# A change to a kernel

A Trainium2 kernel in raw Bass. Each change is traced through the code before it is run; then its result is given, and at the end why.

## The inputs

The reference program's inputs, by name, type and shape:

~~~text
L0_attn_x: float32 [16, 256, 128]
L0_attn_gamma_in: float32 [128]
L0_attn_Wq: float32 [128, 1024]
L0_attn_Wk: float32 [128, 1024]
L0_attn_Wv: float32 [128, 1024]
L0_attn_gnn_w: float32 [2, 64, 64]
L0_attn_gnn_b: float32 [2, 64]
L0_attn_lin_w: float32 [64, 64]
L0_attn_lin_b: float32 [64]
L0_attn_Wo: float32 [1024, 128]
L0_attn_gamma_out: float32 [128]
L0_ffn_norm_weight: float32 [128]
L0_ffn_router_weight: float32 [8, 128]
L0_ffn_gate_up_weight: float32 [8, 704, 128]
L0_ffn_down_weight: float32 [8, 128, 352]
L0_ffn_residual_alpha: float32 []
~~~

## The kernel

This version passes the check below. Parts that the changes do not touch are left out, as marked.

~~~python
from contextlib import ExitStack
import concourse.bass as bass
from concourse import mybir
P = 128
BATCHES, TOKENS, DIM = 16, 256, 128
HEADS, DHEAD = 16, 64
PAIRS = HEADS // 2
TILES = TOKENS // P
HD = HEADS * DHEAD
ALL = BATCHES * TOKENS
EXPERTS, HID = 8, 352
SORTED = BATCHES - 2
# ... lines 13 to 16 left out
SIDE = TILES * CHOICES
ROOM = SORTED * TILES
STEPS = SORTED * SIDE + EXPERTS
# ... lines 20 to 22 left out
CLEAR = 8
CHUNKS = [(c, min(P, HID - c)) for c in range(0, HID, P)]
NC = len(CHUNKS)
# ... lines 26 to 35 left out
        self.sem, self.per = sem, per
    def wait(self, engine, turn, k):
        engine.wait_ge(self.sem, turn * self.per + k)
def build_program(nc, x, wq, wk, wv, wvT, gnn_w, gnn_b, lin_wT, lin_b, wo, gamma_in, gamma_out,
                  norm_w, routerT, guT, downT, alpha, slots, out):
    ctx = ExitStack()
    attn = ExitStack()
    def sb(name, shape, dt=f32, where=ctx):
        return where.enter_context(nc.sbuf_tensor(name, shape, dt))
    def sem(name):
        return ctx.enter_context(nc.semaphore(name))
    with ctx:
        bank = [ctx.enter_context(nc.psum_tensor(f"bank{i}", [P, 512], f32)) for i in range(8)]
        x_all = sb("x_all", [P, BATCHES * TILES, DIM])
        y_all = sb("y_all", [P, BATCHES * TILES, DIM])
        ident = sb("ident", [P, P])
        half = sb("half", [P, TILES])
# ... lines 53 to 58 stand in the diff
        gin = sb("gin", [P, 1])
        yb = sb("yb", [P, 1])
        yT = sb("yT", [P, TOKENS])
# ... lines 62 to 66 left out
        t4 = sb("t4", [P, TILES, DIM])
        z4 = sb("z4", [P, TILES, DIM])
        sq4 = sb("sq4", [P, TILES, DIM])
# ... lines 70 to 74 left out
        iot = sb("iot", [P, EXPERTS])
# ... lines 76 to 80 left out
        eq_bf = sb("eq_bf", [P, SIDE + 1, EXPERTS], bf16)
        zero = sb("zero", [P, CLEAR * DIM])
        comb = sb("comb", [P, BT, EXPERTS])
        before_bf = sb("before_bf", [P, P], bf16)
        ones_bf = sb("ones_bf", [P, P], bf16)
        first_row = sb("first_row", [P, EXPERTS])
        next_row = sb("next_row", [P, EXPERTS])
# ... lines 88 to 91 left out
        tile_from = sb("tile_from", [P, ROOM])
        step_no = sb("step_no", [P, STEPS])
        upto = sb("upto", [P, EXPERTS, EXPERTS])
# ... lines 95 to 108 left out
        def at(name, shape, dt=f32):
            return sb(name, shape, dt, attn)
        raw = at("raw", [P, 3, HD])
        wvt = at("wvt", [P, PAIRS, P])
        linT = at("linT", [P, P])
        maskf = at("maskf", [P, P])
        before_f = at("before_f", [P, P])
        w_hi = at("w_hi", [P, 2, HD], f32r)
        w_lo = at("w_lo", [P, 2, HD], f32r)
        v_hi = at("v_hi", [P, HD], f32r)
        v_lo = at("v_lo", [P, HD], f32r)
# ... lines 120 to 124 left out
        kT = at("kT", [P, 2, 2, TOKENS])
# ... lines 126 to 136 left out
        wo_sb = at("wo_sb", [P, PAIRS, P])
        gw = at("gw", [P, 2, P])
        gb = at("gb", [P, 2])
        cy_hi = at("cy_hi", [P, P], f32r)
        cy_lo = at("cy_lo", [P, P], f32r)
        lwo = at("lwo", [P, PAIRS, P])
        ident_bf = at("ident_bf", [P, P], bf16)
        mask = at("mask", [P, 2, P], bf16)
        idw = at("idw", [P, 2 * P])
# ... lines 146 to 160 left out
        dn = sb("dn", [P, EXPERTS, NC, DIM])
# ... lines 162 to 164 left out
        shT = sb("shT", [P, 2, NC, P])
        zt = sb("zt", [P, 2, BLOCK], f32r)
        zout = sb("zout", [P, UNROLL, DIM])
        got = sb("got", [P, UNROLL, CHOICES, DIM])
# ... lines 169 to 178 stand in the diff
        a_xt = Signal(sem("a_xt"), 1)
        d_xt = Signal(sem("d_xt"), 1)
# ... lines 181 to 188 left out
        p_deg = Signal(sem("p_deg"), PAIRS)
# ... lines 190 to 222 left out
        d_fin, w_out = sem("d_fin"), sem("w_out")
        def xt(t):
# ... lines 225 to 231 stand in the diff
        TABLES = 11
        LOGITS, PLACES = slice(0, TILES * EXPERTS), slice(0, (SIDE + 1) * EXPERTS)
# ... lines 234 to 237 left out
        def live(g, i):
            return not isinstance(g, int) or 0 <= step(g, i) < STEPS
# ... lines 240 to 243 left out
        block = ctx.enter_context(nc.Block())
        @block.sync
# ... lines 246 to 273 stand in the diff
                if e >= 2:
                    sp.wait_ge(k_gu, 2 * (e - 1))
                sp.dma_start(raw_gu[:, e % 2, :], guT[e]).then_inc(w_gu[e % 2], 16)
            def rows_of(regs, g):
                if isinstance(g, int) and not 0 <= g < GROUPS:
                    return None
                sp.load(regs, step_row[0:1, bass.ds(g * UNROLL, UNROLL)])
                return [sp.snap(r, min_val=0, max_val=SLOT_ROWS - P) for r in regs]
            def load(g, i, row):
                if live(g, i - UNROLL):
                    s_tz.wait(sp, step(g, i - UNROLL), 1)
                sp.dma_start(zin[:, i, :], slots[bass.ds(row, P), :]).then_inc(w_zin[i].sem, 16)
            def store(g, i, row):
                d_zout.wait(sp, step(g, i), 1)
                sp.dma_start(slots[bass.ds(row, P), :], zout[:, i, :]).then_inc(w_zout[i].sem, 16)
# ... lines 289 to 296 left out
            store_reg = [sp.alloc_register(f"store_row{i}") for i in range(UNROLL)]
            sp.wait_ge(d_tab, TABLES)
            for g in range(2):
                sorted_group(g)
            with sp.Fori(2, GROUPS) as g:
# ... lines 302 to 305 left out
            for t in range(0, ROOM, BT):
                sp.wait_ge(d_fin, 2 * (t + BT))
                sp.dma_start(ov[:, t:t + BT, :], x_all[:, t:t + BT, :]).then_inc(w_out, 16)
            sp.wait_ge(d_acc, EXPERTS)
            sp.dma_start(ov[:, ROOM:, :], acc[:, :, :]).then_inc(w_out, 16)
# ... lines 311 to 342 stand in the diff
            def graph(b, n):
                s = n % 3
                d_w.wait(pool, b, n + 1)
                nc.gpsimd.tensor_tensor(ea[:, s], ea[:, s],
                                        wgt[:, s, 0:2].unsqueeze(2).to_broadcast([P, 2, P]), ALU.mult)
                nc.gpsimd.tensor_tensor(eb[:, s], eb[:, s],
                                        wgt[:, s, 2:4].unsqueeze(2).to_broadcast([P, 2, 2 * P]),
                                        ALU.mult).then_inc(p_g.sem, 1)
                nc.gpsimd.tensor_tensor(deg[:, s], den[:, s, :].unsqueeze(2).to_broadcast([P, 4, DHEAD]),
                                        rs[:, s, :].unsqueeze(2).to_broadcast([P, 4, DHEAD]),
                                        ALU.mult).then_inc(p_deg.sem, 1)
            def token_power(p, i):
                d_st.wait(pool, p, POWERS[i])
                nc.gpsimd.tensor_tensor(rs4[:, :], ve4[:, :], half[:, :], ALU.pow).then_inc(p_st.sem, 1)
# ... lines 357 to 359 left out
            def phase2(b, before, after):
# ... lines 361 to 364 left out
                if before is not None:
                    token_power(before, 1)
                if after is not None:
                    deviation(after, 1, 7)
                if before is not None:
                    token_power(before, 2)
            def phase1(b, before):
                for n in range(PAIRS):
                    if before is not None and n == PAIRS - 3:
                        d_pl.wait(pool, before, 6)
                    graph(b, n)
                    if before is not None and n == PAIRS - 3:
                        scatter(before, 0)
                    if before is not None and n >= PAIRS - 3:
# ... lines 379 to 390 stand in the diff
            with pool.Fori(1, BATCHES - 1) as b:
                phase2(b, b - 1, b + 1)
# ... lines 393 to 398 left out
            for q in range(ROOM):
# ... lines 400 to 407 left out
        def _(pe):
            def product(o, st, mo, first, last, **more):
                nc_mm = nc.tensor.matmul
                return nc_mm(o, st, mo, start=first, stop=last, **more)
            def product3(o, st_hi, st_lo, mo_hi, mo_lo, first=True, last=True, **more):
# ... lines 413 to 430 stand in the diff
                    mm = nc.tensor.transpose(bank[6][:, xt(t)], xn[:, t, :], ident[:, :])
# ... lines 432 to 437 stand in the diff
                product3(bank[1 + c][:, :], xt_hi[:, xt(t)], xt_lo[:, xt(t)],
                         v_hi[:, cols], v_lo[:, cols]).then_inc(s_v.sem, 1)
            def queries_keys(b, n):
# ... lines 441 to 445 left out
                cols = slice(n * P, (n + 1) * P)
                product3(bank[0][:, 0:TOKENS], w_hi[:, 0, cols], w_lo[:, 0, cols], xt_hi[:, :], xt_lo[:, :])
                product3(bank[0][:, TOKENS:], w_hi[:, 1, cols], w_lo[:, 1, cols],
                         xt_hi[:, :], xt_lo[:, :]).then_inc(s_qk.sem, 1)
            def scores(b, n):
# ... lines 451 to 457 left out
                product(bank[1][:, 0:2 * P], q[:, xt(0)], k[:, :, xt(0)], False, True).then_inc(s_s.sem, 1)
# ... lines 459 to 464 left out
            def transposes(b, n):
# ... lines 466 to 474 left out
                for a in range(2):
                    mm = nc.tensor.transpose(bank[4][:, a * P:(a + 1) * P], eb[:, s, a, P:], ident[:, :])
                mm.then_inc(s_t.sem, 1)
            def mixed(o, left, n):
                for tile, moving, cols in ((0, gt0, slice(0, TOKENS)), (1, gt1, slice(P, TOKENS))):
                    for a in range(2):
                        rows = slice(a * DHEAD, (a + 1) * DHEAD)
                        mm = product(o[rows, cols], left(tile, a), moving[:, n, a, :], tile == 0,
                                     tile == 1, skip_group_check=True)
                return mm
            def differences(b, n):
# ... lines 486 to 491 left out
                for t in range(TILES):
                    mm = nc.tensor.transpose(bank[5][:, TOKENS + t * P:TOKENS + (t + 1) * P],
                                             vnat[:, t, n * P:(n + 1) * P], ident[:, :])
                mm.then_inc(s_d.sem, 1)
            def degrees(b, n):
                p_deg.wait(pe, b, n + 1)
                if n >= 1:
                    d_a.wait(pe, b, n)
                for t in range(TILES):
                    mm = nc.tensor.transpose(
                        bank[6][:, xt(t)],
                        deg[:, n % 3, 2 * t:2 * t + 2, :].rearrange("p a c -> p (a c)"), ident[:, :])
                mm.then_inc(s_deg.sem, 1)
            def output_natural(b):
                d_yT.wait(pe, b, 1)
                for t in range(TILES):
# ... lines 508 to 513 stand in the diff
                product(bank[n % 2][:, 0:TOKENS], gw[:, 0, :], gvT[:, n, :], True, True).then_inc(s_f1.sem, 1)
            def layer2_in(b, n):
                a_f1.wait(pe, b, n + 1)
                if n >= 2:
                    a_g1.wait(pe, b, n - 1)
                for t in range(TILES):
                    mm = product(bank[2 + n % 2][:, xt(t)], f1T[:, n % 4, xt(t)], gw[:, 1, :], True, True)
                mm.then_inc(s_g1.sem, 1)
            def layer2(b, n):
                a_g1.wait(pe, b, n + 1)
                if n >= 2:
                    d_z2.wait(pe, b, n - 1)
                mixed(bank[4 + n % 2][:, 0:TOKENS],
                      lambda t, a: g1[:, n % 2, t, a * DHEAD:(a + 1) * DHEAD], n).then_inc(s_h2.sem, 1)
# ... lines 528 to 533 stand in the diff
                product(bank[7][:, 0:TOKENS], lwo[:, n, :], f2T[:, n % 2, :], False, False)
            def output_attended(b, pairs):
                if pairs[0] == 0:
                    d_a.wait(pe, b, PAIRS)
                for n in pairs:
                    mm = product(bank[7][:, 0:TOKENS], wo_sb[:, n, :], aT[:, n, :], False, n == PAIRS - 1)
                if n == PAIRS - 1:
                    mm.then_inc(s_y.sem, 1)
            HALVES = (range(0, PAIRS // 2), range(PAIRS // 2, PAIRS))
            def phase1(b, before, tokens_of=None):
                for n in range(PAIRS + 2):
                    if n == PAIRS + 1:
                        layer1(b, 1)
                        if tokens_of is not None:
                            d_pl.wait(pe, tokens_of, 3)
                        output_start(b, before)
                    if n >= 2:
                        transposes(b, n - 2)
                    if n + 1 < PAIRS:
# ... lines 553 to 558 stand in the diff
                        if n == 2:
                            d_ch.wait(pe, tokens_of, 1)
                        if n == 4:
                            d_y.wait(pe, before, 1)
                            places(tokens_of)
                    if n == 0 and before is not None:
                        output_graph(before, PAIRS - 1)
                    if n <= 1 and before is not None:
# ... lines 567 to 601 left out
            def tokens_transposed(p, o):
                d_st.wait(pe, p, NORMED)
                for t in range(TILES):
                    mm = nc.tensor.transpose(o[:, xt(t)], z4[:, t, :], ident[:, :])
                mm.then_inc(s_zt.sem, 1)
            def logits(p, o):
                a_zt.wait(pe, p, 1)
                for t in range(TILES):
                    mm = product(o[:, t * EXPERTS:(t + 1) * EXPERTS], zT[:, xt(t)], rtT[:, :], True, True)
                mm.then_inc(s_lg.sem, 1)
            def places(p):
# ... lines 613 to 615 left out
                for c in range(SIDE):
                    mm = product(o[:, c + 1:, :], ones_bf[:, :],
                                 eq_bf[:, c:c + 1, :].to_broadcast([P, SIDE - c, EXPERTS]), False, c == SIDE - 1,
                                 skip_group_check=True)
                mm.then_inc(s_pre.sem, 1)
# ... lines 621 to 627 left out
            def slots_transposed(g, i):
# ... lines 629 to 632 left out
                nc.tensor.transpose(bank[4][:, 0:P], zin[:, s, :], ident[:, :]).then_inc(s_tz.sem, 1)
            def sorted_gate_up(g, i, expert):
# ... lines 635 to 643 left out
                for part in range(2):
                    mm = product3(bank[2 * part + i % 2][:, 0:HID], sz_hi[:, i % 2, :], sz_lo[:, i % 2, :],
                                  half_of(gu_hi, part), half_of(gu_lo, part))
                    if part == 0:
                        mm.then_inc(s_gu.sem, 1)
                mm.then_inc(s_gu.sem, 1)
            def hidden_transposed(g, i):
# ... lines 651 to 655 left out
                for c in range(NC):
                    mm = nc.tensor.transpose(bank[5 + i % 2][:, xt(c)], shid[:, i % 2, xt(c)], ident[:, :])
                mm.then_inc(s_ht.sem, 1)
            def sorted_down(g, i, expert):
# ... lines 660 to 665 left out
                for c in range(NC):
                    mm = product(bank[7][:, 0:DIM], shT[:, i % 2, c, :],
                                 dn[:, bass.ds(e, 1), c, :].rearrange("p o d -> p (o d)"), c == 0, c == NC - 1)
                mm.then_inc(s_down.sem, 1)
# ... lines 670 to 683 left out
            def kept_tokens(g, i):
                if isinstance(g, int):
# ... lines 686 to 695 left out
            def sorted_stage():
                d_z1.wait(pe, BATCHES - 1, PAIRS)
                a_g1.wait(pe, BATCHES - 1, PAIRS)
# ... lines 699 to 704 stand in the diff
                    sorted_group(g)
                expert = {i - UNROLL: e for i, e in sorted_group(GROUPS - 1).items()}
# ... lines 707 to 709 left out
            def gate_up(i):
                e, c = i // NC, i % NC
                at_, n = CHUNKS[c]
                for part, o, done in ((0, bank[i % 2], s_gt), (1, bank[2 + i % 2], s_up)):
                    cols = slice(part * HID + at_, part * HID + at_ + n)
                    if part == 0 and i >= 2:
                        pe.wait_ge(a_sg, i - 1)
                    if part == 1 and i >= 2:
# ... lines 718 to 720 left out
            def down(e):
                pe.wait_ge(d_h, (e + 1) * NC)
                if e >= 2:
                    pe.wait_ge(d_acc, e - 1)
                for t in range(BT):
                    for c, (_, n) in enumerate(CHUNKS):
                        mm = product(bank[4 + e % 2][:, xt(t)], hT[0:n, e % 2, c, xt(t)], dn[0:n, e, c, :],
                                     c == 0, c == NC - 1)
                mm.then_inc(s_dn, 1)
            def every_expert():
                pe.wait_ge(d_zt, 2 * KEPT)
                d_hid.wait(pe, STEPS, 0)
                for i in range(EXPERTS * NC):
                    gate_up(i)
                    if i == 0:
                        a_ht.wait(pe, STEPS, 0)
                        pe.wait_ge(d_comb, KEPT)
# ... lines 738 to 749 stand in the diff
            with pe.Fori(1, BATCHES - 1) as b:
                phase2(b, b - 1, b + 1)
# ... lines 752 to 759 left out
            sorted_stage()
            every_expert()
        @block.scalar
# ... lines 763 to 774 stand in the diff
                    s_f1.wait(act, earlier, PAIRS)
                copy(xt_hi[:, :], bank[6][:, 0:TOKENS], scale=gin[:, :]).then_inc(a_xt.sem, 1)
            def values(b, c):
                s_v.wait(act, b, c + 1)
                t, h = c // 2, c % 2
# ... lines 780 to 785 stand in the diff
                    done = copy(kT[rows, n % 2, a, :], bank[0][rows, TOKENS:], scale=SCALE)
                done.then_inc(a_qk.sem, 1)
# ... lines 788 to 796 left out
            def graph(b, n):
                s_t.wait(act, b, n + 1)
                copy(gt0[:, n, :, :], bank[3][:, :].rearrange("p (a i) -> p a i", a=2))
                copy(gt1[:, n, :, :], bank[4][:, 0:2 * P].rearrange("p (a i) -> p a i", a=2)).then_inc(a_gt.sem, 1)
            def differences(b, n):
                s_d.wait(act, b, n + 1)
                copy(gvT[:, n, :], bank[5][:, 0:TOKENS])
                copy(vT[:, n, :], bank[5][:, TOKENS:]).then_inc(a_d.sem, 1)
# ... lines 805 to 808 left out
            def layer2_in(b, n):
                s_g1.wait(act, b, n + 1)
                copy(g1[:, n % 2, :, :],
# ... lines 812 to 816 left out
            def phase1(b, tokens_of=None):
                for n in range(PAIRS + 2):
                    if n >= 2:
                        graph(b, n - 2)
                    if n + 1 < PAIRS:
                        queries_keys(b, n + 1)
# ... lines 823 to 828 stand in the diff
                        differences(b, n - 2)
                    if tokens_of is not None and n == 2:
                        shares_ratio(tokens_of)
            def phase2(b, before, after):
                layer2_in(b, 0)
                for n in range(2, PAIRS + 2):
# ... lines 835 to 838 left out
                    if n == 8 and after is not None:
                        x_high(after, b)
                    if after is not None and n == 9:
# ... lines 842 to 848 left out
            def tokens_transposed(p, o):
                s_zt.wait(act, p, 1)
                copy(zT[:, :], o[:, 0:TOKENS], scale=normw[:, :]).then_inc(a_zt.sem, 1)
# ... lines 852 to 854 left out
            def slots_high(g, i):
# ... lines 856 to 860 left out
                copy(sz_hi[:, i % 2, :], bank[4][:, 0:P], scale=normw[:, :]).then_inc(a_zh.sem, 1)
# ... lines 862 to 868 left out
            def hidden_transposed(g, i):
# ... lines 870 to 874 left out
                copy(shT[:, i % 2, :, :],
                     bank[5 + i % 2][:, 0:NC * P].rearrange("p (c n) -> p c n", c=NC)).then_inc(a_ht.sem, 1)
# ... lines 877 to 894 left out
            def every_expert():
                for i in range(EXPERTS * NC):
                    n = CHUNKS[i % NC][1]
                    act.wait_ge(s_gt, i + 1)
# ... lines 899 to 907 stand in the diff
                values(0, c)
            phase1(0)
# ... lines 910 to 916 left out
            shares_ratio(BATCHES - 1)
            every_expert()
# ... lines 919 to 949 stand in the diff
            def stats(b, src, step):
                for t in range(TILES):
                    done = V.bn_stats(stat[:, t, :], src(t))
# ... lines 953 to 960 left out
            def normalise(b, step, power, o, src):
# ... lines 962 to 968 left out
            def norm_step(b, i):
                if i == 0:
                    stats(b, x_tile(b), 0)
                if i == 1:
                    aggregate(b, 1)
                if i == 2:
                    normalise(b, 3, 1, xh, x_tile(b))
                if i == 3:
                    wait_ahead(d_ln, b, 4)
                    stats(b, lambda t: xh[:, t, :], 4)
                if i == 4:
                    aggregate(b, 5)
                if i == 5:
                    normalise(b, 7, 2, xn, lambda t: xh[:, t, :])
            def x_low(b):
                a_xt.wait(dve, b, 1)
                V.scalar_tensor_tensor(xt_lo[:, :], bank[6][:, 0:TOKENS], gin[:, :],
                                       xt_hi[:, :].bitcast(f32), ALU.mult, ALU.subtract).then_inc(d_xt.sem, 1)
# ... lines 987 to 1006 left out
            def difference(b, n):
                a_d.wait(dve, b, n + 1)
                V.tensor_tensor(dT[:, :], gvT[:, n, :], vT[:, n, :], ALU.subtract).then_inc(d_d.sem, 1)
# ... lines 1010 to 1013 left out
            def output_bias(b):
                s_y.wait(dve, b, 1)
                V.tensor_scalar(yT[:, :], bank[7][:, 0:TOKENS], yb[:, :], None, ALU.add).then_inc(d_yT.sem, 1)
# ... lines 1017 to 1020 left out
            def phase1(b, before, tokens_of=None):
                for n in range(PAIRS + 2):
# ... lines 1023 to 1026 left out
                    if n < PAIRS:
                        maxima(b, n, 0)
                    if n >= 3:
# ... lines 1030 to 1035 stand in the diff
                        output_kept(before)
                    if tokens_of is not None:
                        routing(tokens_of, n)
                    if n >= PAIRS:
                        layer1_out(b, n - PAIRS)
                        if before is not None:
# ... lines 1042 to 1067 left out
            def split_gate_up(e):
# ... lines 1069 to 1071 left out
                V.tensor_tensor(gu_lo[:, e, :], raw_gu[:, e % 2, :], gu_hi[:, e, :].bitcast(f32),
                                ALU.subtract).then_inc(k_gu, 1)
# ... lines 1074 to 1083 left out
            def norm_tokens(p, step):
# ... lines 1085 to 1134 left out
                elif step == 9:
                    s = Steps(d_st, p, 11)
                    for t in range(TILES):
                        last = V.scalar_tensor_tensor(sq4[:, t, :], t4[:, t, :], 1.0, t4[:, t, :], ALU.mult,
# ... lines 1139 to 1151 left out
            def choose(p, part, o=None):
# ... lines 1153 to 1162 left out
                elif part == 1:
# ... lines 1164 to 1170 left out
                    for r in range(CHOICES):
                        last = V.tensor_tensor(eq[:, r, :, :], iot[:, :].unsqueeze(1).to_broadcast([P, TILES, EXPERTS]),
# ... lines 1173 to 1213 left out
            def step_table(i):
# ... lines 1215 to 1246 left out
                if i == 5:
                    dve.wait_ge(d_tab, 10)
                    V.tensor_tensor(step_f[:, 1, :], step_f[:, 1, :], step_no[:, :], ALU.add).then_inc(k_row, 1)
                    dve.wait_ge(k_row, 1)
                    then(V.tensor_scalar(step_row[:, :], step_f[:, 1, :], float(P), None, ALU.mult))
            def slots_low(g, i):
# ... lines 1253 to 1255 left out
                V.scalar_tensor_tensor(sz_lo[:, i % 2, :], bank[4][:, 0:P], normw[:, :],
                                       sz_hi[:, i % 2, :].bitcast(f32), ALU.mult, ALU.subtract).then_inc(d_zlo.sem, 1)
# ... lines 1258 to 1266 left out
            def slots_out(g, i):
# ... lines 1268 to 1273 left out
                V.tensor_copy(zout[:, s, :], bank[7][:, 0:DIM]).then_inc(d_zout.sem, 1)
            def kept_split(p):
                m = p - SORTED
                cols = slice(m * TOKENS, (m + 1) * TOKENS)
                a_zt.wait(dve, p, 1)
                V.tensor_copy(zt[:, 0, cols], zT[:, :]).then_inc(d_zt, 1)
                dve.wait_ge(d_zt, 2 * m + 1)
                V.tensor_tensor(zt[:, 1, cols], zT[:, :], zt[:, 0, cols].bitcast(f32), ALU.subtract).then_inc(d_zt, 1)
            def kept_weights(p):
                m = p - SORTED
                d_ch.wait(dve, p, d_ch.per)
                for r in range(CHOICES):
                    last = V.tensor_tensor(eq[:, r, :, :], eq[:, r, :, :],
# ... lines 1287 to 1343 left out
            def add_expert(e):
# ... lines 1345 to 1347 left out
                for t in range(BT):
                    src = x_all[:, ROOM + t, :] if e == 0 else acc[:, t, :]
                    last = V.scalar_tensor_tensor(acc[:, t, :], bank[4 + e % 2][:, xt(t)], comb[:, t, e:e + 1], src,
# ... lines 1351 to 1360 left out
            def every_expert():
                q = 0
                for i in range(EXPERTS * NC):
                    hidden(i)
                    if i % NC == 1 and i > NC:
                        add_expert(i // NC - 1)
                    if i >= 3:
                        finish(q)
                        q += 1
                add_expert(EXPERTS - 1)
# ... lines 1371 to 1381 stand in the diff
            with dve.Fori(1, BATCHES - 2) as b:
                phase2(b, b - 1, b + 1)
# ... lines 1384 to 1389 left out
def kernel(**inputs):
# ... lines 1391 to 1394 left out
    given = dict(
        x=a["attn_x"].reshape(ALL, DIM), wq=a["attn_Wq"], wk=a["attn_Wk"], wv=a["attn_Wv"],
        wvT=a["attn_Wv"].T, gnn_w=a["attn_gnn_w"], gnn_b=a["attn_gnn_b"], lin_wT=a["attn_lin_w"].T,
        lin_b=a["attn_lin_b"].reshape(DHEAD, 1), wo=a["attn_Wo"], gamma_in=a["attn_gamma_in"].reshape(DIM, 1),
        gamma_out=a["attn_gamma_out"].reshape(1, DIM), norm_w=a["ffn_norm_weight"].reshape(DIM, 1),
        routerT=a["ffn_router_weight"].T, guT=a["ffn_gate_up_weight"].transpose(0, 2, 1),
# ... lines 1401 to 1409 left out
~~~

## The check

Each version is built for the chip and then run in the instruction-level simulator with its race detector on. The run must end, and the outputs must be finite and agree with the reference within bounds. A version can fail by a data race, a semaphore race, a deadlock, NaN or inf, wrong values, a read of memory that it has not written, or a refusal by the build. The simulator fills memory that was never written with NaN and refuses most reads of bytes that still belong to an earlier tile.

## Change 1, to the kernel above

~~~diff
--- before.py
+++ after.py
@@ -53,6 +53,7 @@
         gout = sb("gout", [P, DIM])
         normw = sb("normw", [P, 1])
         hold = sb("hold", [P, 1])
+        warm = sb("warm", [P, 1])
         rtT = sb("rtT", [P, EXPERTS])
         alph = sb("alph", [P, 1])
         lb = sb("lb", [P, 1])
@@ -169,10 +170,14 @@
         hT = sb("hT", [P, 2, NC, BLOCK])
         sg = sb("sg", [P, 2, BLOCK])
         acc = sb("acc", [P, BT, DIM])
-        w_x0, w_x, w_w, w_small = sem("w_x0"), sem("w_x"), sem("w_w"), sem("w_small")
+        w_x0, w_x, w_small, w_fold = sem("w_x0"), sem("w_x"), sem("w_small"), sem("w_fold")
+        w_gin, w_raw = sem("w_gin"), [sem(f"w_raw{i}") for i in range(3)]
         w_gu = [sem(f"w_gu{i}") for i in range(2)]
         w_dn = sem("w_dn")
-        k_pool, k_dve, k_pe, k_act = sem("k_pool"), sem("k_dve"), sem("k_pe"), sem("k_act")
+        k_pads, k_half, k_ident, k_kt, k_idw = sem("k_pads"), sem("k_half"), sem("k_ident"), sem("k_kt"), sem("k_idw")
+        k_consts, k_shape, k_dn0 = sem("k_consts"), sem("k_shape"), sem("k_dn0")
+        k_high, k_low, k_vlow, k_casts = sem("k_high"), sem("k_low"), sem("k_vlow"), sem("k_casts")
+        k_fold, k_kept, k_cy, k_alph = sem("k_fold"), sem("k_kept"), sem("k_cy"), sem("k_alph")
         d_ln = Signal(sem("d_ln"), 8)
         p_ln = Signal(sem("p_ln"), 2)
         s_xt = Signal(sem("s_xt"), 1)
@@ -225,7 +230,8 @@
             return slice(t * P, (t + 1) * P)
         def tokens(b):
             return bass.ds(b * TILES, TILES)
-        SMALL_ALL = 17 * 16
+        SMALL_ALL = 12 * 16
+        FOLD_ALL = 6 * 16
         POWERS = (3, 9, 13)
         NORMED = 14
         GAP, ONE_HOT = 3, 7
@@ -246,28 +252,35 @@
         def _(sp):
             xv = x.rearrange("(t p) d -> p t d", p=P)
             sp.dma_start(x_all[:, 0:TILES, :], xv[:, 0:TILES, :]).then_inc(w_x0, 16)
-            for dst, src in ((gin[:, :], gamma_in), (normw[:, :], norm_w), (rtT[:, :], routerT),
-                             (gout[:, :], gamma_out.to_broadcast([P, DIM])),
-                             (alph[:, :], alpha.to_broadcast([P, 1]))):
-                sp.dma_start(dst, src).then_inc(w_small, 16)
-            for n, w in enumerate((wq, wk, wv)):
-                sp.dma_start(raw[:, n, :], w).then_inc(w_w, 16)
-            sp.dma_start(wvt[:, :, :], wvT.rearrange("(g p) d -> p g d", p=P)).then_inc(w_w, 16)
-            sp.dma_start(wo_sb[:, :, :], wo.rearrange("(g p) d -> p g d", p=P)).then_inc(w_w, 16)
-            sp.wait_ge(k_pool, 1)
+            sp.dma_start(raw[:, 0, :], wq).then_inc(w_raw[0], 16)
+            sp.dma_start(raw[:, 1, :], wk).then_inc(w_raw[1], 16)
+            sp.dma_start(gin[:, :], gamma_in).then_inc(w_gin, 16)
+            sp.dma_start(raw[:, 2, :], wv).then_inc(w_raw[2], 16)
+            sp.dma_start(wo_sb[:, :, :], wo.rearrange("(g p) d -> p g d", p=P)).then_inc(w_fold, 16)
+            sp.dma_start(wvt[:, :, :], wvT.rearrange("(g p) d -> p g d", p=P)).then_inc(w_fold, 16)
+            sp.wait_ge(k_pads, 1)
+            for h in range(2):
+                at_ = slice(h * DHEAD, (h + 1) * DHEAD)
+                sp.dma_start(linT[at_, at_], lin_wT).then_inc(w_fold, 16)
+                sp.dma_start(lb[at_, :], lin_b).then_inc(w_fold, 16)
             for h in range(2):
                 at_ = slice(h * DHEAD, (h + 1) * DHEAD)
                 for l in range(2):
                     sp.dma_start(gw[at_, l, at_], gnn_w[l]).then_inc(w_small, 16)
                     sp.dma_start(gb[at_, l:l + 1], gnn_b[l:l + 1, :].rearrange("o d -> d o")).then_inc(w_small, 16)
-                sp.dma_start(linT[at_, at_], lin_wT).then_inc(w_small, 16)
-                sp.dma_start(lb[at_, :], lin_b).then_inc(w_small, 16)
+            for dst, src in ((normw[:, :], norm_w), (rtT[:, :], routerT),
+                             (gout[:, :], gamma_out.to_broadcast([P, DIM])),
+                             (alph[:, :], alpha.to_broadcast([P, 1]))):
+                sp.dma_start(dst, src).then_inc(w_small, 16)
             sp.dma_start(x_all[:, TILES:, :], xv[:, TILES:, :]).then_inc(w_x, 16)
-            sp.wait_ge(k_pool, 3)
+            sp.wait_ge(k_consts, 1)
             for r in range(0, SLOT_ROWS, CLEAR * P):
                 sp.dma_start(slots[r:r + CLEAR * P, :].rearrange("(p r) d -> p (r d)", p=P),
                              zero[:, :]).then_inc(w_clear, 16)
-            sp.wait_ge(k_dve, 5)
+            sp.wait_ge(k_low, 2)
+            sp.wait_ge(k_vlow, 2)
+            sp.wait_ge(k_casts, 2)
+            sp.wait_ge(k_fold, 3)
             for c, (at_, n) in enumerate(CHUNKS):
                 sp.dma_start(dn[0:n, :, c, :], downT[:, at_:at_ + n, :].rearrange("e p d -> p e d")).then_inc(w_dn, 16)
             for e in range(EXPERTS):
@@ -311,32 +324,42 @@
             sp.wait_ge(w_out, 16 * (ROOM // BT + 1))
         @block.gpsimd
         def _(pool):
+            nc.gpsimd.memset(half[:, :], -0.5).then_inc(k_half, 1)
             nc.gpsimd.memset(gw[:, :, :], 0.0)
-            nc.gpsimd.memset(linT[:, :], 0.0).then_inc(k_pool, 1)
-            nc.gpsimd.memset(half[:, :], -0.5)
-            nc.gpsimd.memset(zero[:, :], 0.0)
-            nc.gpsimd.memset(before_f[:, :], 1.0)
-            nc.gpsimd.memset(upto[:, :, :], 1.0)
-            nc.gpsimd.memset(ones_bf[:, :], 1.0)
-            nc.gpsimd.memset(eq_bf[:, :, :], 0.0)
+            nc.gpsimd.memset(linT[:, :], 0.0).then_inc(k_pads, 1)
             nc.gpsimd.memset(ident[:, :], 0.0)
-            nc.gpsimd.memset(idw[:, :], 0.0)
             nc.gpsimd.memset(maskf[:, :], 0.0)
-            nc.gpsimd.memset(kT[:, :, :, :], 0.0).then_inc(k_pool, 1)
-            pool.wait_ge(k_pool, 2)
-            for m in (ident[:, :], idw[:, P:2 * P]):
-                nc.gpsimd.affine_select(out=m, in_=m, compare_op=ALU.not_equal, fill=1.0,
-                                        base=0, pattern=[[-1, P]], channel_multiplier=1)
+            nc.gpsimd.memset(idw[:, :], 0.0).then_inc(k_shape, 1)
+            pool.wait_ge(k_shape, 1)
+            nc.gpsimd.affine_select(out=ident[:, :], in_=ident[:, :], compare_op=ALU.not_equal, fill=1.0,
+                                    base=0, pattern=[[-1, P]], channel_multiplier=1)
             nc.gpsimd.affine_select(out=maskf[:, :], in_=maskf[:, :], compare_op=ALU.is_ge, fill=MASKED,
-                                    base=0, pattern=[[-1, P]], channel_multiplier=1)
-            nc.gpsimd.affine_select(out=before_f[:, :], in_=before_f[:, :], compare_op=ALU.is_gt, fill=0.0,
-                                    base=0, pattern=[[1, P]], channel_multiplier=-1)
-            nc.gpsimd.affine_select(out=upto[:, :, :], in_=upto[:, :, :], compare_op=ALU.is_ge, fill=0.0,
-                                    base=0, pattern=[[1, EXPERTS], [-1, EXPERTS]], channel_multiplier=0)
-            for o, by in ((iot, 1), (first_row, ROOM * P), (next_row, ROOM * P), (tile_from, P), (step_no, 1)):
-                done = nc.gpsimd.iota(o[:, :], pattern=[[by, o.shape[1]]], base=0, channel_multiplier=0,
-                                      allow_small_or_imprecise_dtypes=True)
-            done.then_inc(k_pool, 1)
+                                    base=0, pattern=[[-1, P]], channel_multiplier=1).then_inc(k_ident, 1)
+            def more_constants():
+                nc.gpsimd.affine_select(out=idw[:, P:2 * P], in_=idw[:, P:2 * P], compare_op=ALU.not_equal, fill=1.0,
+                                        base=0, pattern=[[-1, P]], channel_multiplier=1).then_inc(k_idw, 1)
+                nc.gpsimd.memset(kT[:, :, :, :], 0.0).then_inc(k_kt, 1)
+            def low_values():
+                pool.wait_ge(k_high, 3)
+                for h in range(2):
+                    cols = slice(h * 512, (h + 1) * 512)
+                    nc.gpsimd.tensor_tensor(v_lo[:, cols], raw[:, 2, cols], v_hi[:, cols].bitcast(f32),
+                                            ALU.subtract).then_inc(k_vlow, 1)
+            def late_constants():
+                nc.gpsimd.memset(zero[:, :], 0.0)
+                nc.gpsimd.memset(before_f[:, :], 1.0)
+                nc.gpsimd.memset(upto[:, :, :], 1.0)
+                nc.gpsimd.memset(ones_bf[:, :], 1.0)
+                nc.gpsimd.memset(eq_bf[:, :, :], 0.0).then_inc(k_shape, 1)
+                pool.wait_ge(k_shape, 2)
+                nc.gpsimd.affine_select(out=before_f[:, :], in_=before_f[:, :], compare_op=ALU.is_gt, fill=0.0,
+                                        base=0, pattern=[[1, P]], channel_multiplier=-1)
+                nc.gpsimd.affine_select(out=upto[:, :, :], in_=upto[:, :, :], compare_op=ALU.is_ge, fill=0.0,
+                                        base=0, pattern=[[1, EXPERTS], [-1, EXPERTS]], channel_multiplier=0)
+                for o, by in ((iot, 1), (first_row, ROOM * P), (next_row, ROOM * P), (tile_from, P), (step_no, 1)):
+                    done = nc.gpsimd.iota(o[:, :], pattern=[[by, o.shape[1]]], base=0, channel_multiplier=0,
+                                          allow_small_or_imprecise_dtypes=True)
+                done.then_inc(k_consts, 1)
             def deviation(b, step, d_step):
                 d_ln.wait(pool, b, d_step)
                 nc.gpsimd.tensor_tensor(rstd[:, :], ve[:, :], half[:, 0:TILES], ALU.pow).then_inc(p_ln.sem, 1)
@@ -379,12 +402,20 @@
                         scatter(before, n - (PAIRS - 4))
                 if before is not None:
                     z_free.wait(pool, before, z_free.per)
+            pool.wait_ge(k_half, 1)
             deviation(0, 0, 3)
+            more_constants()
             deviation(0, 1, 7)
-            pool.wait_ge(k_dve, 5)
-            nc.gpsimd.memset(dn[CHUNKS[-1][1]:P, :, NC - 1, :], 0.0).then_inc(k_pool, 1)
-            pool.wait_ge(k_pool, 4)
+            low_values()
+            late_constants()
             phase1(0, None)
+            p_deg.wait(pool, 0, PAIRS)
+            pool.wait_ge(k_low, 2)
+            pool.wait_ge(k_vlow, 2)
+            pool.wait_ge(k_casts, 2)
+            pool.wait_ge(k_fold, 3)
+            nc.gpsimd.memset(dn[CHUNKS[-1][1]:P, :, NC - 1, :], 0.0).then_inc(k_dn0, 1)
+            pool.wait_ge(k_dn0, 1)
             phase2(0, None, 1)
             phase1(1, None)
             pool.wait_ge(w_clear, 16 * (SLOT_ROWS // (CLEAR * P)))
@@ -413,18 +444,21 @@
                 product(o, st_hi, mo_lo, first, False, **more)
                 product(o, st_lo, mo_hi, False, False, **more)
                 return product(o, st_hi, mo_hi, False, last, **more)
-            def prepare_weights():
-                pe.wait_ge(k_pool, 3)
-                pe.wait_ge(w_w, 5 * 16)
-                pe.wait_ge(w_small, SMALL_ALL)
+            def folded_lin(part):
+                if part == 0:
+                    pe.wait_ge(w_fold, FOLD_ALL)
+                else:
+                    pe.wait_ge(k_kept, 1)
+                for g in range(4 * part, 4 * part + 4):
+                    mm = product(bank[7][:, (g % 4) * P:(g % 4 + 1) * P], linT[:, :], wo_sb[:, g, :], True, True)
+                mm.then_inc(k_fold, 1)
+            def folded_rest():
+                pe.wait_ge(k_kept, 2)
                 for g in range(PAIRS):
-                    mm = product(bank[2 + g // 4][:, (g % 4) * P:(g % 4 + 1) * P], linT[:, :], wo_sb[:, g, :], True, True)
-                mm.then_inc(k_pe, 1)
+                    product(bank[7][:, 0:P], wvt[:, g, :], wo_sb[:, g, :], g == 0, g == PAIRS - 1)
                 for g in range(PAIRS):
-                    mm = product(bank[4][:, 0:P], wvt[:, g, :], wo_sb[:, g, :], g == 0, g == PAIRS - 1)
-                for g in range(PAIRS):
-                    mm = product(bank[5][:, 0:1], wo_sb[:, g, :], lb[:, :], g == 0, g == PAIRS - 1)
-                mm.then_inc(k_pe, 1)
+                    mm = product(bank[7][:, P:P + 1], wo_sb[:, g, :], lb[:, :], g == 0, g == PAIRS - 1)
+                mm.then_inc(k_fold, 1)
             def x_transposed(b):
                 d_ln.wait(pe, b, 8)
                 for t in range(TILES):
@@ -432,6 +466,8 @@
                 mm.then_inc(s_xt.sem, 1)
             def values(b, c, earlier):
                 t, h = c // 2, c % 2
+                if earlier is None and c == 0:
+                    pe.wait_ge(k_vlow, 2)
                 if earlier is not None:
                     (d_z1, a_g1, a_g1, d_z2)[c].wait(pe, earlier, (PAIRS, PAIRS - 1, PAIRS, PAIRS - 1)[c])
                 cols = slice(h * 512, (h + 1) * 512)
@@ -508,6 +544,8 @@
                     mm = nc.tensor.transpose(bank[7][:, xt(t)], yT[:, xt(t)], ident[:, :])
                 mm.then_inc(s_yn.sem, 1)
             def layer1(b, n):
+                if isinstance(b, int) and b == 0 and n == 0:
+                    pe.wait_ge(w_small, SMALL_ALL)
                 a_d.wait(pe, b, n + 1)
                 if n >= 2:
                     d_z1.wait(pe, b, n - 1)
@@ -528,6 +566,8 @@
             def output_start(b, before):
                 if before is not None:
                     d_y.wait(pe, before, 1)
+                else:
+                    pe.wait_ge(k_cy, 2)
                 product3(bank[7][:, 0:TOKENS], cy_hi[:, :], cy_lo[:, :], xt_hi[:, :], xt_lo[:, :], last=False)
             def output_graph(b, n):
                 a_f2.wait(pe, b, n + 1)
@@ -553,6 +593,11 @@
                         queries_keys(b, n + 1)
                     if n < PAIRS:
                         scores(b, n)
+                    if before is None:
+                        if n in (2, 3):
+                            folded_lin(n - 2)
+                        if n == 4:
+                            folded_rest()
                     if tokens_of is not None:
                         if n == 1:
                             logits(tokens_of, bank[6])
@@ -699,6 +744,7 @@
                 d_z2.wait(pe, BATCHES - 1, PAIRS)
                 pe.wait_ge(k_gu, 2 * EXPERTS)
                 pe.wait_ge(w_dn, 16 * NC)
+                pe.wait_ge(k_dn0, 1)
                 for g in range(2):
                     sorted_group(g)
                 with pe.Fori(2, GROUPS - 1) as g:
@@ -738,12 +784,13 @@
                     if i % NC == 0 and i > 0:
                         down(i // NC - 1)
                 down(EXPERTS - 1)
-            prepare_weights()
+            pe.wait_ge(k_ident, 1)
             x_transposed(0)
-            pe.wait_ge(k_dve, 5)
+            pe.wait_ge(k_low, 2)
             queries_keys(0, 0)
             for c in range(4):
                 values(0, c, None)
+            pe.wait_ge(k_casts, 1)
             phase1(0, None)
             phase2(0, None, 1)
             phase1(1, 0)
@@ -763,12 +810,14 @@
         def _(act):
             def copy(o, i, **more):
                 return nc.scalar.activation(o, i, ACT.Copy, **more)
-            def prepare_weights():
-                act.wait_ge(k_pe, 1)
-                copy(lwo[:, 0:4, :], bank[2][:, :].rearrange("p (g n) -> p g n", g=4))
-                copy(lwo[:, 4:8, :], bank[3][:, :].rearrange("p (g n) -> p g n", g=4))
-                act.wait_ge(k_pe, 2)
-                copy(yb[:, :], bank[5][:, 0:1]).then_inc(k_act, 1)
+            def high_weights():
+                for n, o in ((0, w_hi[:, 0, :]), (1, w_hi[:, 1, :]), (2, v_hi[:, :])):
+                    act.wait_ge(w_raw[n], 16)
+                    copy(o, raw[:, n, :]).then_inc(k_high, 1)
+            def folded_lin(part):
+                act.wait_ge(k_fold, part + 1)
+                copy(lwo[:, 4 * part:4 * part + 4, :],
+                     bank[7][:, :].rearrange("p (g n) -> p g n", g=4)).then_inc(k_kept, 1)
             def x_high(b, earlier):
                 s_xt.wait(act, b, 1)
                 if earlier is not None:
@@ -780,6 +829,8 @@
                 copy(vnat[:, t, h * 512:(h + 1) * 512], bank[1 + c][:, :]).then_inc(a_v.sem, 1)
             def queries_keys(b, n):
                 s_qk.wait(act, b, n + 1)
+                if isinstance(b, int) and b == 0 and n == 0:
+                    act.wait_ge(k_kt, 1)
                 copy(qT[:, n % 2, :], bank[0][:, 0:TOKENS])
                 for a in range(2):
                     rows = slice(a * DHEAD, (a + 1) * DHEAD)
@@ -823,6 +874,11 @@
                     if n < PAIRS:
                         exps(b, n, 0)
                         exps(b, n, 1)
+                    if isinstance(b, int) and b == 0:
+                        if n in (2, 3):
+                            folded_lin(n - 2)
+                    if isinstance(b, int) and b == 0 and n == PAIRS:
+                        act.wait_ge(w_small, SMALL_ALL)
                     if n >= PAIRS:
                         gelu1(b, n - PAIRS)
                     if n >= 2:
@@ -899,9 +955,10 @@
                     if i >= 2:
                         act.wait_ge(d_h, i - 1)
                     nc.scalar.activation(sg[0:n, i % 2, :], bank[i % 2][0:n, :], ACT.Silu).then_inc(a_sg, 1)
-            act.wait_ge(w_small, SMALL_ALL)
-            act.wait_ge(k_pool, 2)
-            prepare_weights()
+            act.wait_ge(k_half, 1)
+            copy(warm[:, :], half[:, 0:1])
+            high_weights()
+            act.wait_ge(w_gin, 16)
             x_high(0, None)
             queries_keys(0, 0)
             for c in range(4):
@@ -919,31 +976,30 @@
         @block.vector
         def _(dve):
             V = nc.vector
-            def prepare_weights():
-                dve.wait_ge(k_pool, 3)
+            def low_weights(n):
+                dve.wait_ge(k_high, n + 1)
+                V.tensor_tensor(w_lo[:, n, :], raw[:, n, :], w_hi[:, n, :].bitcast(f32),
+                                ALU.subtract).then_inc(k_low, 1)
+            def mask_casts():
+                dve.wait_ge(k_ident, 1)
                 V.tensor_copy(ident_bf[:, :], ident[:, :])
-                V.tensor_copy(before_bf[:, :], before_f[:, :])
                 for a in range(2):
-                    V.tensor_copy(mask[:, a, :], maskf[:, :])
-                dve.wait_ge(w_w, 5 * 16)
-                V.tensor_copy(v_hi[:, :], raw[:, 2, :])
-                for n in range(2):
-                    done = V.tensor_copy(w_hi[:, n, :], raw[:, n, :])
-                done.then_inc(k_dve, 1)
-                dve.wait_ge(k_dve, 1)
-                V.tensor_tensor(v_lo[:, :], raw[:, 2, :], v_hi[:, :].bitcast(f32), ALU.subtract)
-                for n in range(2):
-                    done = V.tensor_tensor(w_lo[:, n, :], raw[:, n, :], w_hi[:, n, :].bitcast(f32), ALU.subtract)
-                done.then_inc(k_dve, 1)
-                dve.wait_ge(k_pe, 2)
-                V.tensor_copy(cy_hi[:, :], bank[4][:, 0:P]).then_inc(k_dve, 1)
-                dve.wait_ge(k_dve, 3)
-                V.tensor_tensor(cy_lo[:, :], bank[4][:, 0:P], cy_hi[:, :].bitcast(f32),
-                                ALU.subtract).then_inc(k_dve, 1)
-                dve.wait_ge(k_act, 1)
+                    done = V.tensor_copy(mask[:, a, :], maskf[:, :])
+                done.then_inc(k_casts, 1)
+            def before_cast():
+                dve.wait_ge(k_consts, 1)
+                V.tensor_copy(before_bf[:, :], before_f[:, :]).then_inc(k_casts, 1)
+            def folded_values():
+                dve.wait_ge(k_fold, 3)
+                V.tensor_copy(yb[:, :], bank[7][:, P:P + 1])
+                V.tensor_copy(cy_hi[:, :], bank[7][:, 0:P]).then_inc(k_cy, 1)
+                dve.wait_ge(k_cy, 1)
+                V.tensor_tensor(cy_lo[:, :], bank[7][:, 0:P], cy_hi[:, :].bitcast(f32),
+                                ALU.subtract).then_inc(k_cy, 1)
+            def small_weights():
                 dve.wait_ge(w_small, SMALL_ALL)
-                dve.wait_ge(k_dve, 4)
-                V.tensor_scalar(alph[:, :], alph[:, :], -0.5, 2.0, ALU.max, ALU.min).then_inc(k_dve, 1)
+                V.tensor_scalar(alph[:, :], alph[:, :], -0.5, 2.0, ALU.max, ALU.min).then_inc(k_alph, 1)
+                dve.wait_ge(k_alph, 1)
             def wait_ahead(signal, turn, k):
                 signal.wait(dve, turn, k)
                 V.memset(hold[:, :], 0.0)
@@ -1030,6 +1086,8 @@
                         attended(b, n - 3)
                     if n < PAIRS:
                         maxima(b, n, 1)
+                    if before is None and n == 4:
+                        folded_values()
                     if n == 2 and before is not None:
                         output_bias(before)
                     if n == 3 and before is not None:
@@ -1371,11 +1429,18 @@
                 for q in range(q, ROOM):
                     finish(q)
             dve.wait_ge(w_x0, 16)
-            for i in range(6):
+            for i in range(5):
                 norm_step(0, i)
-            prepare_weights()
+            low_weights(0)
+            norm_step(0, 5)
+            low_weights(1)
+            dve.wait_ge(w_gin, 16)
             x_low(0)
+            mask_casts()
+            before_cast()
+            dve.wait_ge(k_idw, 1)
             phase1(0, None)
+            small_weights()
             dve.wait_ge(w_x, 16)
             phase2(0, None, 1)
             phase1(1, 0)
~~~

### Trace

1. The hunks, in order.
- New `warm` [128,1].
- `w_w`, `k_pool`, `k_dve`, `k_pe`, `k_act` give way to `w_fold`, `w_gin`, `w_raw[0..2]` and sixteen `k_*`.
- `SMALL_ALL` 12·16, `FOLD_ALL` 6·16.
- SP: DMAs regrouped, new waits before the `slots` clearing and before `dn`.
- Pool: constants split into early, `more_constants` and `late_constants`; `low_values` writes `v_lo`.
- Pool main: new order; the `dn` memset follows `phase1(0, None)`.
- PE: `folded_lin` and `folded_rest`, all in bank 7.
- PE `values`, `layer1`, `output_start`: waits on `k_vlow`, `w_small`, `k_cy`.
- PE `phase1`: folds at n = 2, 3, 4. `sorted_stage` waits on `k_dn0`. PE main: `k_ident`, `k_low`, `k_casts`.
- ACT: `high_weights`, `folded_lin`, the `k_kt` wait, calls in `phase1`, new start.
- DVE: `low_weights`, casts, `folded_values` at n = 4, `small_weights`, new start.

2. Do DMA counts match? `w_small`: 2·2·2 = 8 for `gw` and `gb`, plus 4, gives 12. `w_fold`: `wo_sb`, `wvt`, 2·(`linT`, `lb`) gives 6. `w_gin` and each `w_raw` carry one DMA, waited at 16. The Trainium skill, "DMA: Bandwidth & Descriptors", warns that a partial count on a shared semaphore proves nothing; each of these waits is for the full total.

3. Can different increments meet a compute wait? `k_high` (3) and `k_kept` (2) come from ACT only, `k_low`, `k_casts` and `k_cy` (2 each) from DVE only, `k_fold` (3) from PE only. `k_vlow` is waited only at its total, 2. `k_shape` reaches 2 only in `late_constants`, issued after `pool.wait_ge(k_shape, 1)`. Each value has one meaning.

4. Does the start deadlock? ACT needs `k_half` and `w_raw`, so `k_high` reaches 3 with no help from DVE or PE. DVE runs norm steps 0 to 4 (needing `deviation(0, 0, 3)`), `low_weights(0)`, step 5 (needing `deviation(0, 1, 7)`), `low_weights(1)`. Pool between the two deviations runs `more_constants`, which has no wait. PE transposes after `d_ln` 8, ACT runs `x_high`, DVE `x_low`. `before_cast` needs `k_consts`, which depends on `k_high` 3 and `d_ln` 7 only. No cycle forms.

5. Who writes the weights before the first read? `w_hi[:, n]`: ACT, then `dve.wait_ge(k_high, n + 1)`, then `pe.wait_ge(k_low, 2)` before `queries_keys(0, 0)`. `v_hi`: ACT's third copy, `pool.wait_ge(k_high, 3)`, `v_lo` columns 0:512 and 512:1024, then `pe.wait_ge(k_vlow, 2)` at c = 0. The reads of `raw` by DVE and Pool inherit `w_raw` through `k_high`. `gin` is waited by both readers, ACT and DVE, through `w_gin`.

6. Are the new operands legal? The Trainium skill, "PSUM — Partial Sum Buffer", bars GpSimd from PSUM; `low_values` touches SBUF only. ACT reads SBUF or bank 7, DVE reads one PSUM input per instruction. Float32r outputs from ACT (`w_hi`, `v_hi`) and GpSimd (`v_lo`) are the new combinations. Whether these engines may write that dtype, the Trainium skill does not say; this stays a residual risk without printed evidence of refusal.

7. The waits that went with `k_pool`. `gw` and `linT` zeros: `sp.wait_ge(k_pads, 1)` precedes the block DMAs. `ident`, `maskf`: memset, `k_shape` 1, select, `k_ident`, waited by PE before `x_transposed(0)` and by `mask_casts`. `ident_bf`, `mask`: `pe.wait_ge(k_casts, 1)` precedes `scores(0, 0)`. `kT`: `act.wait_ge(k_kt, 1)` precedes ACT's first write. `idw`: DVE waits on `k_idw`; its reader is left out. `zero`: SP waits on `k_consts`. `iot`, `upto`, `eq_bf`, `step_no`: `before_cast` holds DVE until `k_consts`. Several increments sit on the last of a run of independent Pool instructions, each core taking them in order; every dependent in-place select follows a `k_shape` wait. `half` is covered by `k_half` on Pool and ACT, and `warm` has no printed reader.

8. Bank 7, trip by trip in `phase1(0, None)`.
- n = 2: PE waits `w_fold` 96, writes g = 0..3 to columns 0:128 up to 384:512, `k_fold` = 1. ACT copies to `lwo[:, 0:4]`, `k_kept` = 1.
- n = 3: PE waits `k_kept` 1, writes g = 4..7, `k_fold` = 2. ACT fills `lwo[:, 4:8]`, `k_kept` = 2.
- n = 4: PE waits `k_kept` 2, writes columns 0:128, then column 128, `k_fold` = 3. DVE reads both, `k_cy` = 2.
- n = 9: `output_start` waits `k_cy` 2.
One engine holds the bank at a time. The printed calls of `output_graph` and the n <= 1 branch require `before is not None`.

9. Do the groups in bank 7 damage each other? By the Trainium skill, "PSUM — Partial Sum Buffer", a first matmul clears bits over the bank but not data, and matmuls complete in program order. The `wvt` group finishes g = 7 before the `lb` group starts, so its sum stays. The `lb` group starts with `g == 0` and so overwrites the leftover of g = 5 in column 128. `output_start` starts afresh over 0:256.

10. Do the fold waits close a cycle in the loop? ACT's `folded_lin(0)` at n = 2 needs PE's n = 2 fold, which needs a DMA only. PE's n = 3 fold needs ACT's n = 2 copy, behind `exps(0, 2, ·)`, fed by `scores(0, 2)`, already issued. PE's n = 4 fold needs ACT's n = 3 copy, behind `exps(0, 3, ·)`. DVE's `folded_values` at n = 4 follows `maxima(0, 4, 1)`, fed by `scores(0, 4)`, issued just before `folded_rest`. The position of `degrees` is left out. In the printed lines every fold wait points at the same or an earlier trip.

11. `lwo`, `cy_*`, `yb`. PE has seen `k_kept` 2 before any `output_graph`. `yb` is written by DVE, followed by one instruction and `dve.wait_ge(k_cy, 1)`; `output_bias` reads it after `s_y`, which follows `k_cy` 2.

12. The late small weights. `gw`, `rtT`: PE waits in `layer1(0, 0)`, whose call is left out; `layer1(b, 1)` stands at n = 9. `gb`, `normw`: ACT waits at n = 8 before `gelu1(0, 0)`. `gout`, `alph`, `normw` on DVE: `small_weights` follows `phase1(0, None)`, and `k_alph` orders the in-place clamp. The body of `layer1_out` is left out.

13. Reuse of freed bytes. `dn` is 8·3·128·4 = 12288 bytes, the size of `raw` (3·1024·4). A `raw_gu` of 2·704·4 = 5632 bytes would equal `wvt` + `linT` + `maskf` + `before_f` (4096 + 3·512). The closing of `attn` is left out. Taken as aliased: `raw` has its last reads at `k_low` 2 and `k_vlow` 2, `maskf` and `before_f` at `k_casts` 2, `wvt` and `linT` at `k_fold` 3. SP waits on all four, and so does Pool before its memset. The memset covers partitions 96:128 of chunk 2, the DMA 0:96. PE waits `w_dn` 48 and `k_dn0` 1 before reading. SP issues the rest of `x_all` before these waits, so `w_x` is not held back.

14. Resources. Eight semaphores become 24, against the 256 on the core, of which some are reserved; the total cannot be formed from the printed lines. SBUF grows by one column.

15. No fault follows from the printed lines. Residual risks, in order: a build refusal of the float32r output on GpSimd, the semaphore total, an unseen reader of a delayed constant. The riskiest new access is the `dn` and `raw_gu` DMA over the freed weights, closed by the four waits ending in `sp.wait_ge(k_fold, 3)`; next is the reuse of bank 7, closed by `pe.wait_ge(k_cy, 2)`. The version is expected to pass.

Verdict before the run: it passes the check (chance of passing: 66 in 100).

### Result

The version passed the check. It also gave the right result on a Trainium2 chip.

## Why change 1 passed

A near version failed with a data race:

~~~text
RaceCondition: Serialization hazard (Pool instruction with Q7 core 0 writing SBUF partitions 96-111 then Pool instruction with Q7 core 6 writing SBUF partitions 96-111): the earlier instruction is Pool instruction #56 and engine Pool is only synchronized with Pool instructions through #55 when the current instruction issues; two Q7 cores both reading, or both writing, the same 16 SBUF partitions at the same time can corrupt data and hang the Pool engine (seen on trn2 hardware). Make the Pool engine wait for the earlier instruction's completion before it issues the current one.
Earlier instruction:
[cut]
~~~

From that version to this one:

~~~diff
--- before.py
+++ after.py
@@ -416,4 +416,5 @@
             pool.wait_ge(k_fold, 3)
             nc.gpsimd.memset(dn[CHUNKS[-1][1]:P, :, NC - 1, :], 0.0).then_inc(k_dn0, 1)
+            pool.wait_ge(k_dn0, 1)
             phase2(0, None, 1)
             phase1(1, None)
~~~

The exposed place is `nc.gpsimd.memset(dn[CHUNKS[-1][1]:P, :, NC - 1, :], 0.0)`. It is the one printed Pool write that does not span 128 partitions: 352 − 256 = 96, so it covers 96:128.

The deciding rule comes from the message: two Q7 cores must not write the same 16 partitions at once. The message names cores and partitions, not bytes. Instruction #56, core 0 on partitions 96-111, is this memset: only it increments `k_dn0`, and the added wait on `k_dn0` removes the race. Pool being synchronized through #55 fits `p_deg.wait(pool, 0, PAIRS)` ahead of it. The later write, core 6 on the same partitions, is likely a `deviation` writing `rstd` in `phase2(0, None, 1)`, whose first lines are left out.

`pool.wait_ge(k_dn0, 1)`, the only differing line, holds Pool until the memset completes. `p_deg.wait(pool, 0, PAIRS)` guards the other side, against the writes of `graph`. Before the change, `pool.wait_ge(k_pool, 4)` stood after the same memset.

The Trainium skill, "GPSIMD Engine Reference", agrees that consecutive Pool instructions are no barrier between cores. The near version on a chip: not run.

The trace in hindsight. One claim is false, in step 6: float32r output from ACT is not a new combination. The kernel before the change already has ACT write `xt_hi` and `sz_hi`, which DVE reads through `.bitcast(f32)`; only the GpSimd output `v_lo` is new. Steps 7, 8 and 13 carried the verdict, by matching removed waits to new ones, ordering bank 7 and checking the reuse of freed bytes. Step 7 leaves one removed wait unmatched, `pool.wait_ge(k_pool, 4)`.

The trace missed the risk that the near version shows. Step 13 checks the `dn` memset against SP, PE and the freed weights only; neither `pool.wait_ge(k_dn0, 1)` nor `p_deg.wait(pool, 0, PAIRS)` is examined. Step 7's "each core taking them in order" was applied to 128-partition instructions and does not cover this memset.

Step 13 guessed the aliasing from equal sizes (12288 and 5632 bytes); steps 7, 10 and 12 rested on left-out lines. The build accepted the float32r outputs and the semaphore count, and the chip run gave the right result.

To carry over. When a change moves a GpSimd instruction that covers only part of the partitions and starts above partition 0, check that Pool waits for completion both before and after it. Check this even where the neighbouring Pool instructions write other tensors.
